# A change to a kernel

A Trainium2 kernel in Tile. Each change is traced through the code before it is run; then its result is given, and at the end why.

## The inputs

From the reference program:

~~~python
kernel_name = 'mk_adaln_d2_jaxref_r8_c3ef0d'
~~~

The reference program's inputs, by name, type and shape:

~~~text
L0_attn_x: float32 [8, 512, 128]
L0_attn_Wqkv: float32 [128, 384]
L0_attn_bqkv: float32 [384]
L0_attn_Wout: float32 [128, 128]
L0_attn_bout: float32 [128]
L0_ffn_w_gate: float32 [352, 128]
L0_ffn_w_up: float32 [352, 128]
L0_ffn_w_down: float32 [128, 352]
L0_c: float32 [8, 128]
L0_wmod: float32 [128, 768]
L1_attn_w_qkv: float32 [384, 128]
L1_attn_b_qkv: float32 [384]
L1_attn_w1_write: float32 [64, 128]
L1_attn_w2_write: float32 [64, 128]
L1_attn_w1_read: float32 [64, 128]
L1_attn_w2_read: float32 [64, 128]
L1_attn_w_out: float32 [128, 128]
L1_attn_b_out: float32 [128]
L1_attn_decay_logits: float32 [16]
L1_attn_bias_scale: float32 [16]
L1_ffn_w1_w: float32 [512, 128]
L1_ffn_w1_s: float32 [512]
L1_ffn_w2_w: float32 [512, 128]
L1_ffn_w2_s: float32 [512]
L1_ffn_h1_w: float32 [512, 512]
L1_ffn_h1_s: float32 [512]
L1_ffn_h2_w: float32 [512, 512]
L1_ffn_h2_s: float32 [512]
L1_ffn_w3_w: float32 [128, 512]
L1_ffn_w3_s: float32 [128]
L1_c: float32 [8, 128]
L1_wmod: float32 [128, 768]
~~~

## The kernel

This version passes the check below. Parts that the changes do not touch are left out, as marked.

~~~python
from contextlib import ExitStack
import numpy as np
import concourse.bass as bass
import concourse.tile as tile
from concourse import mybir
from concourse._compat import with_exitstack
from concourse.masks import make_identity
F32 = mybir.dt.float32
BF16 = mybir.dt.bfloat16
AF = mybir.ActivationFunctionType
ALU = mybir.AluOpType
AX = mybir.AxisListType
PSUM = bass.MemoryType.PSUM
P = 128
B, T, D = 8, 512, 128
NT = T // P
FF0, CH0 = 352, 88
NC0 = FF0 // CH0
FF1 = 512
NC1 = FF1 // P
H, DH, NL = 16, 8, 6
VW = DH + 1
NG = H // 4
KR = DH + NL
NEG = -1.0e30
@with_exitstack
def kernel_body(ctx: ExitStack, tc: tile.TileContext, a: dict, out: bass.AP):
# ... lines 28 to 43 stand in the diff
        return t
    def load_rows(name, n, pool=const):
        return load(name, [P, n], a[name].partition_broadcast(P), nc.scalar, pool)
    X = const.tile([P, B * NT, D], F32, name="X")
    def load_x(b):
        nc.sync.dma_start(
            out=X[:, b * NT : (b + 1) * NT, :],
# ... lines 51 to 57 stand in the diff
    setup = tc.tile_pool(name="setup", bufs=1)
    sp = setup.__enter__()
    cT0 = load("c0T", [P, B], eng=nc.scalar, pool=sp)
    cT1 = load("c1T", [P, B], eng=nc.scalar, pool=sp)
    wmod0 = load("wmod0", [P, 6 * D], eng=nc.scalar, pool=sp)
    wmod1 = load("wmod1", [P, 6 * D], eng=nc.scalar, pool=sp)
    wqkv0 = load("wqkv0", [P, 3 * D], eng=nc.scalar, pool=c0)
    for b in range(1, 4):
        load_x(b)
    bqk0 = load("bqk0", [P, 2], eng=nc.scalar, pool=c0)
    bv0 = load_rows("bv0", D, c0)
    wout0 = load("wout0", [P, D], eng=nc.scalar, pool=c0)
    bout0 = load_rows("bout0", D, c0)
    for b in range(4, B):
        load_x(b)
    wg_raw = load(
        "w_gate", [CH0, NC0, D], a["w_gate"].rearrange("(c p) k -> p c k", p=CH0), pool=c0
    )
    wu_raw = load("w_up", [CH0, NC0, D], a["w_up"].rearrange("(c p) k -> p c k", p=CH0), pool=c0)
    wd_raw = load("w_down", [D, FF0], pool=c0)
    wA = load("wA", [P, 3 * D])
    wB = load("wB", [P, 192])
    wC = load("wC", [P, 64])
    bA = load_rows("bA", 3 * D)
    wo1 = load("wo1", [P, D])
    bo1 = load_rows("bo1", D)
    dec = const.tile([P, H + NG], F32, name="dec")
    nc.scalar.dma_start(out=dec[:, 0:H], in_=a["decay"].partition_broadcast(P))
    nc.scalar.dma_start(out=dec[:, H : H + NG], in_=a["decay_cols"])
    bsc = load_rows("bias_scale", H)
    rowsgn = load("rowsgn", [P, 3])
    w1 = load("w1", [P, FF1])
    w2 = load("w2", [P, FF1])
    scl = load("scl", [P, 4, NC1])
    h1 = load("h1", [P, NC1, FF1], a["h1"].rearrange("(k p) o -> p k o", p=P))
    h2 = load("h2", [P, NC1, FF1], a["h2"].rearrange("(k p) o -> p k o", p=P))
    w3 = load("w3", [P, NC1, D], a["w3"].rearrange("(k p) o -> p k o", p=P))
    w3s = load_rows("w3s", D)
    ident = const.tile([P, P], F32, name="ident")
    make_identity(nc, ident)
    eps = const.tile([P, 1], F32, name="eps")
    nc.gpsimd.memset(eps, 1.0e-5)
    def ln_stats(tag, half):
        n = B * NT // 2
        st = stat.tile([P, n, 6], F32, tag="st", name=f"st_{tag}_{half}")
        mv = stat.tile([P, n, 2], F32, tag="mv", bufs=4, name=f"mv_{tag}_{half}")
        for i in range(n):
            nc.vector.bn_stats(st[:, i, :], X[:, half * n + i, :])
            nc.vector.bn_aggr(mv[:, i, :], st[:, i, :])
        sd = stat.tile([P, n], F32, tag="sd", name=f"sd_{tag}_{half}")
        nc.scalar.activation(sd, mv[:, :, 1], AF.Sqrt, bias=eps[:, 0:1])
        rstd = stat.tile([P, n], F32, tag="rstd", bufs=4, name=f"rstd_{tag}_{half}")
        nc.vector.reciprocal(rstd, sd)
        return mv, rstd
    def ln_norm(pool, tag, stats, b):
        mv, rstd = stats[b // (B // 2)]
# ... lines 114 to 121 stand in the diff
            )
        return n
    def transposed(src, name):
        pt = tp(name)
        for t in range(NT):
            nc.tensor.transpose(pt[:, t * P : (t + 1) * P], src[:, t, :], ident)
        return pt
    stats = [ln_stats("a0", 0), ln_stats("a0", 1)]
    modT = []
    modb = []
    for l, (cT, wmod, chunks) in enumerate(
        ((cT0, wmod0, (2, 3, 4, 5)), (cT1, wmod1, (2, 5)))
    ):
        sc = sp.tile([P, B], F32, name=f"sc{l}")
        nc.scalar.activation(sc, cT, AF.Silu)
        scb = sp.tile([P, B, P], F32, name=f"scb{l}")
        nc.vector.tensor_copy(scb, sc.unsqueeze(2).to_broadcast([P, B, P]))
        pm = mm(f"modT{l}")
        for j in range(6):
            nc.tensor.matmul(
                pm[:, j * B : (j + 1) * B], lhsT=wmod[:, j * D : (j + 1) * D], rhs=sc,
                start=True, stop=True,
            )
        mt = const.tile([P, 6, B], F32, name=f"mt{l}")
        nc.vector.tensor_copy(mt.rearrange("p j b -> p (j b)"), pm[:, : 6 * B])
        for j in (1, 4):
            nc.vector.tensor_scalar_add(mt[:, j, :], mt[:, j, :], 1.0)
        modT.append(mt)
        nch = len(chunks)
        mb = (const if l else c0).tile([P, B, nch, D], F32, name=f"mb{l}")
        for b in range(B):
            pb = mm(f"modb{l}_{b}")
            for i, j in enumerate(chunks):
                nc.tensor.matmul(
                    pb[:, i * D : (i + 1) * D], lhsT=scb[:, b, :],
                    rhs=wmod[:, j * D : (j + 1) * D], start=True, stop=True,
                )
            nc.scalar.copy(mb[:, b].rearrange("p j d -> p (j d)"), pb[:, : nch * D])
        for i in (0, nch - 1):
            g = mb[:, :, i, :]
            ga = sp.tile([P, B, D], F32, tag="ga", name=f"ga{l}_{i}")
            gs = sp.tile([P, B, D], F32, tag="gs", name=f"gs{l}_{i}")
            nc.vector.scalar_tensor_tensor(ga, g, -1.0, g, ALU.mult, ALU.max)
            nc.vector.tensor_scalar_max(ga, ga, 0.25)
            nc.vector.tensor_scalar(gs, g, 0.0, 2.0, ALU.is_ge, ALU.mult)
            nc.vector.scalar_tensor_tensor(g, gs, -1.0, ga, ALU.add, ALU.mult)
        if l == 0:
            nc.vector.tensor_scalar_add(mb[:, :, 2, :], mb[:, :, 2, :], 1.0)
        modb.append(mb)
    setup.__exit__(None, None, None)
    def rows(ap, n):
        return ap.unsqueeze(1).to_broadcast([ap.shape[0], n, D])
    def add_gated_bias(pool, b, gate, bias):
        gb = pool.tile([P, D], F32, tag="gbias", name=f"gbias_{b}")
        nc.gpsimd.tensor_mul(gb, gate, bias)
        xb = X[:, b * NT : (b + 1) * NT, :]
        nc.gpsimd.tensor_add(xb, xb, rows(gb, NT))
    def fp4(pool, src, np_, n, name):
        nb = n // 16
        def t(tag, shape):
            return pool.tile([P, *shape], F32, tag=f"q_{tag}_{n}", name=f"q_{tag}_{name}")[:np_]
        blocks = src.rearrange("p (g k) -> p g k", k=16)
        amax = t("amax", [nb])
        nc.vector.tensor_reduce(amax, blocks, AX.X, ALU.max, apply_absolute_value=True)
        scale = t("scale", [nb])
        nc.vector.tensor_scalar(scale, amax, 1.0 / 6.0, 1e-12, ALU.mult, ALU.max)
        rs = t("rs", [nb])
        nc.vector.reciprocal(rs, scale)
        nc.vector.tensor_scalar_mul(rs, rs, 1.0 - 2.0 ** -24)
        def over(v):
            return v.unsqueeze(2).to_broadcast([np_, nb, 16])
        xn = t("xn", [n])
        nc.gpsimd.tensor_mul(xn.rearrange("p (g k) -> p g k", k=16), blocks, over(rs))
        big = pool.tile([P, n], BF16, tag=f"q_big_{n}", name=f"q_big_{name}")[:np_]
        nc.scalar.activation(big, xn, AF.Abs, scale=2.0 ** 22)
# ... lines 197 to 200 left out
        nc.vector.tensor_mul(xn.rearrange("p (g k) -> p g k", k=16),
                             lv.rearrange("p (g k) -> p g k", k=16), over(scale))
        return xn
    def attention0(pool, b, stats):
        xb = X[:, b * NT : (b + 1) * NT, :]
        n = ln_norm(pool, "a0", stats, b)
        ga = modb[0][:, b, 0, :]
        add_gated_bias(pool, b, ga, bout0)
        wo = pool.tile([P, D], F32, tag="wo", name=f"wo0_{b}")
        nc.gpsimd.tensor_mul(wo, wout0, ga)
        pt = transposed(n, f"n0T_{b}")
        hT = pool.tile([P, T], F32, tag="hT", name=f"hT0_{b}")
        nc.scalar.activation(
            hT, pt, AF.Identity, bias=modT[0][:, 0, b : b + 1], scale=modT[0][:, 1, b : b + 1]
        )
        qT = pool.tile([P, T], F32, tag="qT", name=f"qT_{b}")
        kT = pool.tile([P, T], F32, tag="kT", name=f"kT_{b}")
        pq = mm(f"pq_{b}")
        nc.tensor.matmul(pq, lhsT=wqkv0[:, 0:D], rhs=hT, start=True, stop=True)
        nc.vector.tensor_scalar(qT, pq, bqk0[:, 0:1], D ** -0.5, ALU.add, ALU.mult)
        pk = mm(f"pk_{b}")
        nc.tensor.matmul(pk, lhsT=wqkv0[:, D : 2 * D], rhs=hT, start=True, stop=True)
        nc.scalar.activation(kT, pk, AF.Identity, bias=bqk0[:, 1:2])
        v = pool.tile([P, NT, D], F32, tag="v", name=f"v_{b}")
        pv = mm(f"pv_{b}")
        for t in range(NT):
            nc.tensor.matmul(
                pv[:, t * P : (t + 1) * P], lhsT=hT[:, t * P : (t + 1) * P],
# ... lines 229 to 231 left out
        pT = pool.tile([P, NT, T], F32, tag="pT", name=f"pT_{b}")
        nm = pool.tile([P, NT], F32, tag="nm", name=f"nm_{b}")
        sums = pool.tile([P, NT], F32, tag="sums", name=f"sums_{b}")
        for t in range(NT):
            s = mm(f"s_{b}_{t}")
            nc.tensor.matmul(s, lhsT=qT[:, t * P : (t + 1) * P], rhs=kT, start=True, stop=True)
            nc.vector.tensor_reduce(nm[:, t : t + 1], s, AX.X, ALU.max, negate=True)
            pr = pool.tile([P, T], F32, tag="pr", bufs=3, name=f"pr_{b}_{t}")
            nc.scalar.activation(
                pr, s, AF.Exp, bias=nm[:, t : t + 1], accum_out=sums[:, t : t + 1]
            )
            pt = tp(f"prT_{b}_{t}")
            for k in range(NT):
                nc.tensor.transpose(pt[:, k * P : (k + 1) * P], pr[:, k * P : (k + 1) * P], ident)
            nc.vector.tensor_copy(
                pT[:, :, t * P : (t + 1) * P], pt.rearrange("p (k q) -> p k q", q=P)
# ... lines 248 to 250 left out
        po = acc(f"po_{b}")
        for k in range(NT):
            nc.tensor.matmul(po, lhsT=v[:, k, :], rhs=pT[:, k, :], start=(k == 0), stop=(k == NT - 1))
        oT = pool.tile([P, T], F32, tag="oT", name=f"oT_{b}")
        nc.scalar.copy(oT, po)
        py = acc(f"py_{b}")
        for t in range(NT):
            nc.tensor.matmul(
                py[:, t * P : (t + 1) * P], lhsT=oT[:, t * P : (t + 1) * P], rhs=wo,
                start=True, stop=True,
            )
        for t in range(NT):
            nc.vector.scalar_tensor_tensor(
                xb[:, t, :], py[:, t * P : (t + 1) * P], rs[:, t : t + 1], xb[:, t, :],
                ALU.mult, ALU.add,
            )
    nstats = []
    with tc.tile_pool(name="p_a0", bufs=2) as pool:
        for b in range(B):
            attention0(pool, b, stats)
            if b % (B // 2) == B // 2 - 1:
                nstats.append(ln_stats("f0", b // (B // 2)))
    stats = nstats
    def ffn0(pool, b, stats, wgT, wuT, wdT):
        xb = X[:, b * NT : (b + 1) * NT, :]
        n = ln_norm(pool, "f0", stats, b)
# ... lines 277 to 281 left out
        pt = transposed(q.rearrange("p (t d) -> p t d", d=D), f"q0T_{b}")
        hT = pool.tile([P, T], F32, tag="hT", name=f"hqT_{b}")
        nc.scalar.copy(hT, pt)
        y = pool.tile([P, NT, FF0], F32, tag="y", name=f"y_{b}")
        for t in range(NT):
            pg, pu = mm(f"pg_{b}_{t}"), mm(f"pu_{b}_{t}")
            x_t = hT[:, t * P : (t + 1) * P]
# ... lines 289 to 295 left out
        yT = pool.tile([CH0, NC0, T], F32, tag="yT", name=f"yT_{b}")
        po = acc(f"pd_{b}")
        for t in range(NT):
            pt = tp(f"yTp_{b}_{t}")
            for c in range(NC0):
                nc.tensor.transpose(pt[:CH0, c * P : (c + 1) * P], q[:, t, c, :], ident)
            nc.scalar.copy(
                yT[:, :, t * P : (t + 1) * P], pt[:CH0].rearrange("p (c q) -> p c q", q=P)
            )
            for c in range(NC0):
                nc.tensor.matmul(
                    po[:, t * P : (t + 1) * P], lhsT=yT[:, c, t * P : (t + 1) * P],
                    rhs=wd[:, c, :], start=(c == 0), stop=(c == NC0 - 1),
                )
        nc.vector.tensor_add(xb, xb, po.rearrange("p (t d) -> p t d", d=D))
    nstats = []
    with tc.tile_pool(name="p_f0", bufs=2) as pool:
# ... lines 313 to 315 left out
        for raw, dst, name in ((wg_raw, wgT, "wg"), (wu_raw, wuT, "wu")):
            q = fp4(pool, raw.rearrange("p c k -> p (c k)"), CH0, NC0 * D, name)
            pt = tp(f"{name}T")
            for c in range(NC0):
                nc.tensor.transpose(
                    pt[:, c * CH0 : (c + 1) * CH0], q[:, c * D : (c + 1) * D], ident[:CH0, :CH0]
                )
            nc.scalar.copy(dst, pt[:, :FF0])
        q = fp4(pool, wd_raw, D, FF0, "wd")
        pt = tp("wdT")
        for c in range(NC0):
            nc.tensor.transpose(pt[:CH0, c * D : (c + 1) * D], q[:, c * CH0 : (c + 1) * CH0], ident)
        nc.scalar.copy(wdT.rearrange("p c d -> p (c d)"), pt[:CH0])
        for b in range(B):
            ffn0(pool, b, stats, wgT, wuT, wdT)
            if b % (B // 2) == B // 2 - 1:
                nstats.append(ln_stats("a1", b // (B // 2)))
    stats = nstats
    layer0.__exit__(None, None, None)
    banks.__exit__(None, None, None)
    def lines_setup(pool):
        e = pool.tile([P, H + NG], F32, tag="dec_e", bufs=1, name="dec_e")
        nc.scalar.activation(e, dec, AF.Exp, scale=-1.0)
        nc.vector.tensor_scalar_add(e, e, 1.0)
        nc.vector.reciprocal(e, e)
        nc.vector.tensor_scalar_max(e, e, 2.0 ** -63)
        lnd = pool.tile([P, H + NG], F32, tag="lnd", bufs=1, name="lnd")
# ... lines 343 to 359 stand in the diff
        )
        nc.vector.tensor_scalar_max(df, df, 0.0)
        dk = pool.tile([P, NG, T], F32, tag="dk", bufs=1, name="dk")
        dq = pool.tile([P, NG, P], F32, tag="dq", bufs=1, name="dq")
        for g in range(NG):
            nc.scalar.activation(dk[:, g, :384], io, AF.Exp, scale=lnd[:, H + g : H + g + 1])
            nc.scalar.activation(dq[:, g, :], iq, AF.Exp, scale=lnd[:, H + g : H + g + 1])
        nc.vector.tensor_copy(dk[:, :, 384:], rowsgn[:, 2:3].unsqueeze(1).to_broadcast([P, NG, P]))
        wdiag = pool.tile([P, H, P], F32, tag="wdiag", bufs=1, name="wdiag")
        for h in range(H):
            nc.scalar.activation(wdiag[:, h, :], df, AF.Exp, scale=lnd[:, h : h + 1])
        nc.gpsimd.affine_select(
            out=wdiag, in_=wdiag, compare_op=ALU.is_gt, fill=0.0, base=0,
            pattern=[[0, H], [-1, P]], channel_multiplier=1,
        )
        bqs = pool.tile([P, D], F32, tag="bqs", bufs=1, name="bqs")
        nc.vector.tensor_scalar_mul(bqs, bA[:, 0:D], DH ** -0.5)
        packs = {}
        for i in range(2):
            for name in ("q", "k"):
                pk = pool.tile(
# ... lines 381 to 392 stand in the diff
        n = ln_norm(pool, "a1", stats, b)
        ga = modb[1][:, b, 0, :]
        add_gated_bias(pool, b, ga, bo1)
        st["wo", b] = wo = pool.tile([P, D], F32, tag="wo", name=f"wo1_{b}")
        nc.gpsimd.tensor_mul(wo, wo1, ga)
        yield
        pt = transposed(n, f"n1T_{b}")
        hT = pool.tile([P, T + 1], F32, tag="hT", bufs=1, name=f"hT1_{b}")
        nc.vector.memset(hT[:, 0:1], 0.0)
        nc.scalar.activation(
            hT[:, 1:], pt, AF.Identity,
            bias=modT[1][:, 0, b : b + 1], scale=modT[1][:, 1, b : b + 1],
        )
# ... lines 406 to 421 stand in the diff
        ln = pool.tile([P, nln, NL], F32, tag="ln", bufs=1, name=f"ln_{b}")
        m2 = pool.tile([P, nln, NL], F32, tag="m2", bufs=1, name=f"m2_{b}")
        for dst, u, w in ((ln, p1, p2), (m2, p2, p1)):
            for i, at, num in ((0, 0, 3), (1, 3, 2), (2, 5, 1)):
                nc.gpsimd.tensor_mul(
                    dst[:, :, at : at + num],
                    u[:, :, i : i + 1].to_broadcast([P, nln, num]),
                    w[:, :, i + 1 : 4],
# ... lines 430 to 438 stand in the diff
            )
            nc.vector.tensor_add(
                kp[:, t, :, NL:KR], heads(pa[:, D : 2 * D]), heads(bA[:, D : 2 * D])
            )
            nc.vector.tensor_add(
                vp[:, t, : H * VW].rearrange("p (h e) -> p h e", e=VW)[:, :, 0:DH],
# ... lines 445 to 569 stand in the diff
                for j in range(4):
                    h = 4 * g + j
# ... lines 572 to 578 stand in the diff
        if g == 0:
            st["o", b] = pool.tile([P, NT, D], F32, tag="o", bufs=2, name=f"o1_{b}")
        o, po = st["o", b], st["po", b, g]
        og = pool.tile([P, NT, P], F32, tag="og", bufs=1, name=f"og_{b}_{g}")
        nc.scalar.copy(og.rearrange("p t q -> p (t q)"), po)
        yield
        pt = transposed(og, f"ogT_{b}_{g}").rearrange("p (r e) -> p r e", e=32)
        rs = pool.tile([P, NT * 4], F32, tag="rs", name=f"rs1_{b}_{g}")
        nc.vector.reciprocal(rs, pt[:, :, DH])
        nc.vector.tensor_mul(
            o[:, :, g * 32 : (g + 1) * 32].rearrange("p t (j e) -> p t j e", e=DH),
            pt[:, :, 0:DH].rearrange("p (t j) e -> p t j e", t=NT),
            rs.rearrange("p (t j) -> p t j", t=NT).unsqueeze(3).to_broadcast([P, NT, 4, DH]),
        )
        yield
        if g == NG - 1:
            xb = X[:, b * NT : (b + 1) * NT, :]
            pt = transposed(o, f"o1T_{b}")
# ... lines 597 to 679 stand in the diff
            g1 = pool.tile([P, HB, NC1, T], F32, tag="g1", bufs=1, name=f"g1_{half}")
            for i in range(HB):
                b = half * HB + i
                n = ln_norm(pool, "f1", stats, b)
                pt = transposed(n, f"n3T_{b}")
                hT = pool.tile([P, T], F32, tag="hT", name=f"hT3_{b}")
                nc.scalar.activation(
                    hT, pt, AF.Identity,
                    bias=modT[1][:, 3, b : b + 1], scale=modT[1][:, 4, b : b + 1],
                )
                for c in range(NC1):
                    pg, pu = mm(f"pg1_{b}_{c}"), mm(f"pu1_{b}_{c}")
                    cols = slice(c * P, (c + 1) * P)
                    nc.tensor.matmul(pg, lhsT=w1[:, cols], rhs=hT, start=True, stop=True)
                    nc.tensor.matmul(pu, lhsT=w2[:, cols], rhs=hT, start=True, stop=True)
                    sg = pool.tile([P, T], F32, tag="silu", name=f"silu1_{b}_{c}")
                    nc.scalar.activation(sg, pg, AF.Silu, scale=scl[:, 0, c : c + 1])
                    nc.vector.scalar_tensor_tensor(
                        g1[:, i, c, :], pu, scl[:, 1, c : c + 1], sg, ALU.mult, ALU.mult
                    )
            for i in range(HB):
                b = half * HB + i
                xb = X[:, b * NT : (b + 1) * NT, :]
                gs = pool.tile([P, D], F32, tag="gs", name=f"gs3_{b}")
                nc.gpsimd.tensor_mul(gs, w3s, modb[1][:, b, 1, :])
                wb = pool.tile([P, NC1, D], F32, tag="wb", name=f"w3b_{b}")
                nc.gpsimd.tensor_mul(wb, w3, rows(gs, NC1))
                src = g1[:, i]
                for l, w in enumerate((h1, h2)):
                    g = pool.tile([P, NC1, T], F32, tag=f"g{l + 2}", name=f"g{l + 2}_{b}")
                    for c in range(NC1):
                        ph = mm(f"ph{l}_{b}_{c}")
                        for k in range(NC1):
                            nc.tensor.matmul(
                                ph, lhsT=w[:, k, c * P : (c + 1) * P], rhs=src[:, k, :],
                                start=(k == 0), stop=(k == NC1 - 1),
                            )
                        nc.scalar.activation(
                            g[:, c, :], ph, AF.Gelu, scale=scl[:, 2 + l, c : c + 1]
                        )
                    src = g
                py = acc(f"py3_{b}")
                for t in range(NT):
                    for k in range(NC1):
                        nc.tensor.matmul(
                            py[:, t * P : (t + 1) * P], lhsT=src[:, k, t * P : (t + 1) * P],
                            rhs=wb[:, k, :], start=(k == 0), stop=(k == NC1 - 1),
                        )
                nc.vector.tensor_add(xb, xb, py.rearrange("p (t d) -> p t d", d=D))
                nc.sync.dma_start(out=out[b].rearrange("(t p) d -> p t d", p=P), in_=xb)
# ... lines 730 to 737 stand in the diff
    return {
        "x": f["L0_attn_x"],
        "wqkv0": f["L0_attn_Wqkv"],
        "bqk0": f["L0_attn_bqkv"][: 2 * D].reshape(2, D).T,
        "bv0": f["L0_attn_bqkv"][2 * D :],
        "wout0": f["L0_attn_Wout"],
        "bout0": f["L0_attn_bout"],
        "w_gate": f["L0_ffn_w_gate"],
        "w_up": f["L0_ffn_w_up"],
        "w_down": f["L0_ffn_w_down"],
        "c0T": f["L0_c"].T,
        "wmod0": f["L0_wmod"],
        "c1T": f["L1_c"].T,
        "wmod1": f["L1_wmod"],
        "wA": f["L1_attn_w_qkv"].T,
        "bA": f["L1_attn_b_qkv"],
        "wC": f["L1_attn_w1_write"].T,
        "wB": np.concatenate(
            [f["L1_attn_w1_read"].T, f["L1_attn_w2_write"].T, f["L1_attn_w2_read"].T], axis=1
        ),
        "wo1": f["L1_attn_w_out"].T,
        "bo1": f["L1_attn_b_out"],
        "decay": f["L1_attn_decay_logits"],
        "decay_cols": np.repeat(f["L1_attn_decay_logits"].reshape(NG, 4), 32, axis=1).T,
        "bias_scale": f["L1_attn_bias_scale"],
        "rowsgn": np.stack(
            [v.ravel() for v in (sign, line, head)], axis=1
        ),
        "w1": f["L1_ffn_w1_w"].T,
        "w2": f["L1_ffn_w2_w"].T,
        "h1": f["L1_ffn_h1_w"].T,
        "h2": f["L1_ffn_h2_w"].T,
        "w3": f["L1_ffn_w3_w"].T,
# ... lines 771 to 775 left out
def kernel(**inputs):
# ... lines 777 to 786 left out
    out = nc.dram_tensor("out_x", (B, T, D), F32, kind="ExternalOutput").ap()
# ... lines 788 to 791 left out
~~~

## The check

Each version is built for the chip and then run in the instruction-level simulator with its race detector on. The run must end, and the outputs must be finite and agree with the reference within bounds. A version can fail by a data race, a semaphore race, a deadlock, NaN or inf, wrong values, a read of memory that it has not written, or a refusal by the build. The simulator fills memory that was never written with NaN and refuses most reads of bytes that still belong to an earlier tile. Tile gives a tile its slot at its first write; tiles of one tag take their slots in the order in which the code first writes them, while other ready work may be reordered; a deadlock over slots is found when the kernel is built.

## Change 1, to the kernel above

~~~diff
--- before.py
+++ after.py
@@ -28,16 +28,15 @@
     nc = tc.nc
     const = ctx.enter_context(tc.tile_pool(name="const", bufs=1))
     stat = ctx.enter_context(tc.tile_pool(name="stat", bufs=2))
-    ps = ctx.enter_context(tc.tile_pool(name="ps", bufs=2, space=PSUM))
-    four = None
+    four, tps = None, 2
     def mm(name):
         return four.tile([P, 512], F32, tag="mm", bufs=4, name=name)
-    def quad(name):
-        return four.tile([P, 4, 512], F32, tag="quad", bufs=1, name=name)
+    def pair(tag, bufs, name):
+        return four.tile([P, 2, 512], F32, tag=tag, bufs=bufs, name=name)
     def tp(name):
-        return ps.tile([P, 512], F32, tag="tp", bufs=2, name=name)
+        return four.tile([P, 512], F32, tag="tp", bufs=tps, name=name)
     def acc(name):
-        return ps.tile([P, 512], F32, tag="acc", bufs=2, name=name)
+        return four.tile([P, 512], F32, tag="acc", bufs=2, name=name)
     def load(name, shape, src=None, eng=None, pool=const):
         t = pool.tile(shape, F32, name=f"c_{name}")
         (eng or nc.sync).dma_start(out=t, in_=a[name] if src is None else src)
@@ -51,7 +50,7 @@
             in_=a["x"][b].rearrange("(t p) d -> p t d", p=P),
         )
     load_x(0)
-    banks = tc.tile_pool(name="ps_l0", bufs=4, space=PSUM)
+    banks = tc.tile_pool(name="ps_l0", bufs=2, space=PSUM)
     four = banks.__enter__()
     layer0 = tc.tile_pool(name="layer0", bufs=1)
     c0 = layer0.__enter__()
@@ -114,8 +113,20 @@
         n = pool.tile(
             [P, NT, D], F32, tag="n", bufs=1 if tag == "a1" else 2, name=f"n_{tag}_{b}"
         )
+        if tag == "a1":
+            i = (b % (B // 2)) * NT
+            nb = stat.tile([P, NT], F32, tag="nb", name=f"nb_{b}")
+            nc.vector.scalar_tensor_tensor(
+                nb, mv[:, i : i + NT, 0], -1.0, rstd[:, i : i + NT], ALU.mult, ALU.mult
+            )
         for t in range(NT):
             i = (b % (B // 2)) * NT + t
+            if tag == "a1":
+                nc.scalar.activation(
+                    n[:, t, :], X[:, b * NT + t, :], AF.Identity, bias=nb[:, t : t + 1],
+                    scale=rstd[:, i : i + 1],
+                )
+                continue
             nc.vector.tensor_scalar(
                 n[:, t, :], X[:, b * NT + t, :], mv[:, i, 0:1], rstd[:, i : i + 1],
                 ALU.subtract, ALU.mult,
@@ -343,17 +354,17 @@
         nc.scalar.activation(lnd, e, AF.Ln)
         nc.vector.tensor_tensor(lnd, lnd, dec, ALU.min)
         nc.vector.tensor_scalar_mul(lnd[:, H:], lnd[:, H:], rowsgn[:, 1:2])
-        io = pool.tile([P, 384], F32, tag="pT", bufs=8, name="io")
+        io = pool.tile([P, 2, T], F32, tag="pr", bufs=4, name="io")[:, 0, :384]
         nc.gpsimd.iota(
             io, pattern=[[-1, 384]], base=384, channel_multiplier=0,
             allow_small_or_imprecise_dtypes=True,
         )
-        iq = pool.tile([P, P], F32, tag="pT", bufs=8, name="iq")
+        iq = pool.tile([P, 2, T], F32, tag="pr", bufs=4, name="iq")[:, 0, :P]
         nc.gpsimd.iota(
             iq, pattern=[[1, P]], base=0, channel_multiplier=0,
             allow_small_or_imprecise_dtypes=True,
         )
-        df = pool.tile([P, P], F32, tag="pT", bufs=8, name="df")
+        df = pool.tile([P, 2, T], F32, tag="pr", bufs=4, name="df")[:, 0, :P]
         nc.gpsimd.iota(
             df, pattern=[[-1, P]], base=0, channel_multiplier=1,
             allow_small_or_imprecise_dtypes=True,
@@ -381,12 +392,21 @@
                     [P, NT, H, 32], F32, tag=f"pack_{name}{i}", bufs=1, name=f"pack_{name}{i}"
                 )
                 nc.gpsimd.memset(pk, 0.0)
+                if name == "k":
+                    nc.gpsimd.memset(pk[:, :, :, KR : KR + 1], 1.0)
                 packs[name, i] = pk
             pk = pool.tile([P, NT, H * VW + 32 - VW], F32, tag=f"pack_v{i}", bufs=1, name=f"pack_v{i}")
             nc.gpsimd.memset(pk, 1.0)
             packs["v", i] = pk
         return dk, dq, wdiag, bqs, packs
-    UNITS = (((0, 0), (1, P)), ((2, 0),), ((3, 0),))
+    UNITS = (((3, 0),), ((2, 0), (0, 3 * P)), ((1, 0),))
+    def rsqrt(out, tmp, v):
+        nc.scalar.activation(tmp, v, AF.Ln)
+        nc.scalar.activation(out, tmp, AF.Exp, scale=-0.5)
+        nc.gpsimd.tensor_mul(tmp, out, out)
+        nc.gpsimd.tensor_mul(tmp, tmp, v)
+        nc.gpsimd.tensor_scalar(tmp, tmp, -0.5, 1.5, ALU.mult, ALU.add)
+        nc.gpsimd.tensor_mul(out, out, tmp)
     def front1(pool, st, b, stats, bqs, packs):
         xb = X[:, b * NT : (b + 1) * NT, :]
         qp, kp, vp = (packs[name, b % 2] for name in "qkv")
@@ -406,16 +426,23 @@
         yield
         pw = pool.tile([P, 2, NT, 2 * H * 4], F32, tag="pw", bufs=1, name=f"pw_{b}")
         heads = lambda ap: ap.rearrange("p (h e) -> p h e", e=DH)
-        for t in range(NT):
-            cur = hT[:, 1 + t * P : 1 + (t + 1) * P]
-            pb = acc(f"pb_{b}_{t}")
-            nc.tensor.matmul(
-                pb[:, 0:64], lhsT=hT[:, t * P : (t + 1) * P], rhs=wC, start=True, stop=True
-            )
-            nc.tensor.matmul(pb[:, 64:256], lhsT=cur, rhs=wB, start=True, stop=True)
-            nc.scalar.copy(pw[:, :, t, :], pb[:, 0:256].rearrange("p (i r) -> p i r", i=2))
-            if t % 2:
-                yield
+        for half in range(2):
+            pb = tp(f"pb_{b}_{half}")
+            for i in range(2):
+                t, at = 2 * half + i, 256 * i
+                nc.tensor.matmul(
+                    pb[:, at : at + 64], lhsT=hT[:, t * P : (t + 1) * P], rhs=wC,
+                    start=True, stop=True,
+                )
+                nc.tensor.matmul(
+                    pb[:, at + 64 : at + 256], lhsT=hT[:, 1 + t * P : 1 + (t + 1) * P], rhs=wB,
+                    start=True, stop=True,
+                )
+            nc.scalar.copy(
+                pw[:, :, 2 * half : 2 * half + 2, :],
+                pb.rearrange("p (t i r) -> p i t r", t=2, i=2),
+            )
+            yield
         nln = NT * 2 * H
         p1 = pw[:, 0].rearrange("p t (r e) -> p (t r) e", e=4)
         p2 = pw[:, 1].rearrange("p t (r e) -> p (t r) e", e=4)
@@ -430,9 +457,24 @@
                 )
             yield
         nc.gpsimd.tensor_sub(ln, ln, m2)
+        nc.scalar.activation(m2, ln, AF.Square)
+        ss = pool.tile([P, nln], F32, tag="ss", bufs=1, name=f"ss_{b}")
+        nc.vector.tensor_reduce(ss, m2, AX.X, ALU.add)
+        nc.vector.tensor_scalar_max(ss, ss, 1e-24)
+        lg = pool.tile([P, nln], F32, tag="lg", bufs=1, name=f"lg_{b}")
+        rn = pool.tile([P, NT, 2, H], F32, tag="rn", bufs=1, name=f"rn_{b}")
+        rv = rn.rearrange("p t w h -> p (t w h)")
+        rsqrt(rv, lg, ss)
+        yield
+        nc.gpsimd.tensor_mul(
+            rn[:, :, 1, :], rn[:, :, 1, :], bsc.unsqueeze(1).to_broadcast([P, NT, H])
+        )
+        yield
+        lnv = ln.rearrange("p (t w h) e -> p t w h e", t=NT, w=2)
+        over = lambda w: rn[:, :, w, :].unsqueeze(3).to_broadcast([P, NT, H, NL])
         for t in range(NT):
             cur = hT[:, 1 + t * P : 1 + (t + 1) * P]
-            pa = acc(f"pa_{b}_{t}")
+            pa = tp(f"pa_{b}_{t}")
             nc.tensor.matmul(pa[:, : 3 * D], lhsT=cur, rhs=wA, start=True, stop=True)
             nc.vector.scalar_tensor_tensor(
                 qp[:, t, :, NL:KR], heads(pa[:, 0:D]), DH ** -0.5, heads(bqs), ALU.mult, ALU.add
@@ -445,125 +487,126 @@
                 heads(pa[:, 2 * D : 3 * D]), heads(bA[:, 2 * D : 3 * D]),
             )
             if t == 1:
-                nc.scalar.activation(m2, ln, AF.Square)
-                ss = pool.tile([P, nln], F32, tag="ss", bufs=1, name=f"ss_{b}")
-                nc.vector.tensor_reduce(ss, m2, AX.X, ALU.add)
-                nc.vector.tensor_scalar_max(ss, ss, 1e-24)
+                nc.gpsimd.tensor_mul(kp[:, :, :, 0:NL], lnv[:, :, 0], over(0))
+                nc.gpsimd.tensor_mul(qp[:, :, :, 0:NL], lnv[:, :, 1, :, ::-1], over(1))
             yield
-        lg = pool.tile([P, nln], F32, tag="lg", bufs=1, name=f"lg_{b}")
-        nc.scalar.activation(lg, ss, AF.Ln)
-        rn = pool.tile([P, NT, 2, H], F32, tag="rn", bufs=1, name=f"rn_{b}")
-        rv = rn.rearrange("p t w h -> p (t w h)")
-        nc.scalar.activation(rv, lg, AF.Exp, scale=-0.5)
-        nc.gpsimd.tensor_mul(lg, rv, rv)
-        nc.gpsimd.tensor_mul(lg, lg, ss)
-        nc.gpsimd.tensor_scalar(lg, lg, -0.5, 1.5, ALU.mult, ALU.add)
-        nc.gpsimd.tensor_mul(rv, rv, lg)
-        nc.gpsimd.tensor_mul(
-            rn[:, :, 1, :], rn[:, :, 1, :], bsc.unsqueeze(1).to_broadcast([P, NT, H])
-        )
-        yield
-        lnv = ln.rearrange("p (t w h) e -> p t w h e", t=NT, w=2)
-        over = lambda w: rn[:, :, w, :].unsqueeze(3).to_broadcast([P, NT, H, NL])
-        nc.gpsimd.tensor_mul(kp[:, :, :, 0:NL], lnv[:, :, 0], over(0))
-        nc.gpsimd.tensor_mul(qp[:, :, :, 0:NL], lnv[:, :, 1, :, ::-1], over(1))
-        yield
-    def prep1(pool, st, b, g, packs, dk, dq):
-        qp, kp = packs["q", b % 2], packs["k", b % 2]
-        pq, pk = tp(f"pqT_{b}_{g}"), tp(f"pkT_{b}_{g}")
-        for src, dst in ((qp, pq), (kp, pk)):
-            for t in range(NT):
-                nc.tensor.transpose(
-                    dst[:, t * P : (t + 1) * P],
-                    src[:, t, 4 * g : 4 * g + 4, :].rearrange("p h e -> p (h e)"), ident,
-                )
-        qT = pool.tile([P, T], F32, tag="qT", name=f"q1T_{b}_{g}")
-        nc.scalar.copy(qT, pq)
-        kT = pool.tile([P, T], F32, tag="kT", name=f"k1T_{b}_{g}")
-        nc.scalar.activation(kT, pk, AF.Copy, scale=rowsgn[:, 0:1])
-        qd = pool.tile([P, NT, P], F32, tag="qd", name=f"qd_{b}_{g}")
+    def prep_q(pool, st, b, g, packs, dq):
+        pt = tp(f"pqT_{b}_{g}")
+        turned(pt, packs["q", b % 2], g)
+        qT = pool.tile([P, T], F32, tag="qT", bufs=1, name=f"q1T_{b}_{g}")
+        nc.scalar.copy(qT, pt)
+        st["qT", b, g], st["qd", b, g] = qT, decayed(pool, "qd", qT, dq, b, g)
+    def turned(pt, src, g):
+        for t in range(NT):
+            nc.tensor.transpose(
+                pt[:, t * P : (t + 1) * P],
+                src[:, t, 4 * g : 4 * g + 4, :].rearrange("p h e -> p (h e)"), ident,
+            )
+    def decayed(pool, tag, qT, dq, b, g):
+        qd = pool.tile([P, NT, P], F32, tag=tag, name=f"{tag}_{b}_{g}")
         nc.gpsimd.tensor_mul(
             qd, qT.rearrange("p (t q) -> p t q", q=P),
             dq[:, g, :].unsqueeze(1).to_broadcast([P, NT, P]),
         )
-        kd = []
-        for t in range(NT):
-            kd.append(
-                pool.tile([P, (t + 1) * P], F32, tag=f"kd{t}", name=f"kd{t}_{b}_{g}")
+        return qd
+    def prep_k(pool, st, b, g, packs, dk):
+        pt = tp(f"pkT_{b}_{g}")
+        turned(pt, packs["k", b % 2], g)
+        kT = pool.tile([P, T], F32, tag="kT", bufs=1, name=f"k1T_{b}_{g}")
+        nc.scalar.activation(kT, pt, AF.Copy, scale=rowsgn[:, 0:1])
+        kd = [None] * NT
+        for t in (3, 2, 0, 1):
+            kd[t] = pool.tile(
+                [P, (t + 1) * P], F32, tag=f"kd{t}", bufs=3, name=f"kd{t}_{b}_{g}"
             )
             nc.gpsimd.tensor_mul(kd[t], kT[:, : (t + 1) * P], dk[:, g, 384 - t * P :])
-        st["prep", b, g] = qT, kT, qd, kd
-    def lines1(pool, st, b, g, wdiag):
-        qT, kT = st["prep", b, g][:2]
-        pi = quad(f"pi_{b}_{g}")
+        st["kT", b, g], st["kd", b, g] = kT, kd
+    def prep_m(pool, st, b, g, packs, dq):
+        pt = tp(f"pmT_{b}_{g}")
+        turned(pt, packs["q", b % 2], g)
+        mT = pool.tile([P, T], F32, tag="mT", bufs=1, name=f"m1T_{b}_{g}")
+        nc.scalar.copy(mT, pt)
+        st["qm", b, g] = decayed(pool, "qm", mT, dq, b, g)
+    def lines1(st, b, g, i):
+        qT, kT = st["qT", b, g], st["kT", b, g]
+        st["pi", b, g, i] = pi = pair("px", 2, f"pi_{b}_{g}_{i}")
         for t in range(NT):
             tile_t = slice(t * P, (t + 1) * P)
-            for j in range(4):
-                rl = slice(32 * j, 32 * j + NL)
+            for j in range(2):
+                rl = slice(32 * (2 * i + j), 32 * (2 * i + j) + NL)
                 nc.tensor.matmul(
                     pi[:, j, tile_t], lhsT=qT[rl, tile_t], rhs=kT[rl, tile_t],
                     start=True, stop=True,
                 )
-        st["bias", b, g] = bias = pool.tile([P, 4, NT, P], F32, tag="bias", name=f"bias_{b}_{g}")
-        for j in range(4):
+    def bias1(pool, st, b, g, i, wdiag):
+        pi = st["pi", b, g, i]
+        st["bias", b, g, i] = bias = pool.tile(
+            [P, 2, NT, P], F32, tag="bias", bufs=5, name=f"bias_{b}_{g}_{i}"
+        )
+        for j in range(2):
             nc.vector.tensor_mul(
                 bias[:, j], pi[:, j].rearrange("p (t k) -> p t k", k=P),
-                wdiag[:, 4 * g + j, :].unsqueeze(1).to_broadcast([P, NT, P]),
+                wdiag[:, 4 * g + 2 * i + j, :].unsqueeze(1).to_broadcast([P, NT, P]),
             )
             nc.gpsimd.affine_select(
                 out=bias[:, j], in_=bias[:, j], compare_op=ALU.is_ge, fill=NEG, base=0,
                 pattern=[[0, NT], [-1, P]], channel_multiplier=1,
             )
-    def scores1(st, b, g, u):
-        qT, kT, qd, kd = st["prep", b, g]
-        st["s", b, g, u] = s = quad(f"s1_{b}_{g}_{u}")
+    def scores1(st, b, g, u, i):
+        st["s", b, g, u, i] = s = pair("px", 2, f"s1_{b}_{g}_{u}_{i}")
         for t, at in UNITS[u]:
-            for j in range(4):
-                rk = slice(32 * j, 32 * j + KR)
+            for j in range(2):
+                rk = slice(32 * (2 * i + j), 32 * (2 * i + j) + KR)
                 nc.tensor.matmul(
-                    s[:, j, at : at + (t + 1) * P], lhsT=qd[rk, t, :], rhs=kd[t][rk, :],
-                    start=True, stop=True,
-                )
-    def softmax1(pool, st, b, g, u, i):
-        s, bias, unit, two = st["s", b, g, u], st["bias", b, g], UNITS[u], slice(2 * i, 2 * i + 2)
-        if i == 0:
-            st["pr", b, g, u] = (
-                pool.tile([P, 4, T], F32, tag="pr", name=f"pr1_{b}_{g}_{u}"),
-                pool.tile([P, 2, 4], F32, tag="nm", bufs=4, name=f"nm1_{b}_{g}_{u}"),
-            )
-        pr, nm = st["pr", b, g, u]
+                    s[:, j, at : at + (t + 1) * P], lhsT=st["qd", b, g][rk, t, :],
+                    rhs=st["kd", b, g][t][rk, :], start=True, stop=True,
+                )
+    def maxima1(st, b, g, u, i, packs):
+        s, bias, unit = st["s", b, g, u, i], st["bias", b, g, i], UNITS[u]
+        t = unit[0][0]
         if len(unit) == 2:
-            diag = s[:, two].rearrange("p j (n c) -> p j n c", c=2 * P)[:, :, :, 0:P]
-            nc.vector.tensor_add(diag, diag, bias[:, two, 0:2, :])
+            diag, tiles = s[:, :, t * P :], bias[:, :, t::-t, :]
+            diag = diag.rearrange("p j (n c) -> p j n c", c=P)
         else:
-            t = unit[0][0]
-            diag = s[:, two, t * P : (t + 1) * P]
-            nc.vector.tensor_add(diag, diag, bias[:, two, t, :])
-        for n, (t, at) in enumerate(unit):
-            end = at + (t + 1) * P
-            nc.vector.tensor_reduce(nm[:, n, two], s[:, two, at:end], AX.X, ALU.max, negate=True)
-        for j in (2 * i, 2 * i + 1):
-            for n, (t, at) in enumerate(unit):
-                end = at + (t + 1) * P
-                nc.scalar.activation(
-                    pr[:, j, at:end], s[:, j, at:end], AF.Exp, bias=nm[:, n, j : j + 1]
-                )
-    def width1(u):
+            diag, tiles = s[:, :, t * P : (t + 1) * P], bias[:, :, t, :]
+        nc.vector.tensor_add(diag, diag, tiles)
+        h = 4 * g + 2 * i
+        for t, at in unit:
+            nc.vector.tensor_reduce(
+                packs["q", b % 2][:, t, h : h + 2, KR], s[:, :, at : at + (t + 1) * P], AX.X,
+                ALU.max, negate=True,
+            )
+    def bank2(st, b, g, u, i):
+        st["p", b, g, u, i] = p = pair("py", 1, f"s2_{b}_{g}_{u}_{i}")
+        bias = st["bias", b, g, i]
+        for j in range(2):
+            for n, (t, at) in enumerate(UNITS[u]):
+                nc.tensor.matmul(
+                    p[:, j, at + t * P : at + (t + 1) * P], lhsT=bias[:, j, t, :], rhs=ident,
+                    is_transpose=True, start=(n == 0), stop=False, skip_group_check=True,
+                )
+    def scores2(st, b, g, u, i):
+        p = st["p", b, g, u, i]
+        for t, at in UNITS[u]:
+            for k in range(t + 1):
+                for j in range(2):
+                    rk = slice(32 * (2 * i + j), 32 * (2 * i + j) + KR + 1)
+                    nc.tensor.matmul(
+                        p[:, j, at + k * P : at + (k + 1) * P],
+                        lhsT=st["kd", b, g][t][rk, k * P : (k + 1) * P],
+                        rhs=st["qm", b, g][rk, t, :], start=False, stop=True,
+                        skip_group_check=True,
+                    )
+    def exp1(pool, st, b, g, u, i):
         t, at = UNITS[u][-1]
-        return at + (t + 1) * P
-    def turn1(pool, st, b, g, u, j):
-        pr, width = st["pr", b, g, u][0], width1(u)
-        pt = tp(f"pr1T_{b}_{g}_{u}_{j}")
-        for c in range(0, width, P):
-            nc.tensor.transpose(pt[:, c : c + P], pr[:, j, c : c + P], ident)
-        pT = pool.tile([P, T], F32, tag="pT", bufs=8, name=f"p1T_{b}_{g}_{u}_{j}")
-        st["pT", b, g, u, j] = pT, pt
-    def turned1(st, b, g, u, j):
-        pT, pt = st["pT", b, g, u, j]
-        nc.scalar.copy(pT[:, : width1(u)], pt[:, : width1(u)])
+        end = at + (t + 1) * P
+        st["pr", b, g, u, i] = pr = pool.tile(
+            [P, 2, T], F32, tag="pr", bufs=4, name=f"pr1_{b}_{g}_{u}_{i}"
+        )
+        nc.scalar.activation(pr[:, :, :end], st["p", b, g, u, i][:, :, :end], AF.Exp)
     def values1(st, b, g, u, packs):
         if u == 0:
-            st["po", b, g] = acc(f"po1_{b}_{g}")
+            st["po", b, g] = four.tile([P, 512], F32, tag="po", bufs=1, name=f"po1_{b}_{g}")
         po, vp = st["po", b, g], packs["v", b % 2]
         for t, at in UNITS[u]:
             for k in range(t + 1):
@@ -572,7 +615,7 @@
                     nc.tensor.matmul(
                         po[32 * j : 32 * j + 32, t * P : (t + 1) * P],
                         lhsT=vp[:, k, h * VW : h * VW + 32],
-                        rhs=st["pT", b, g, u, j][0][:, at + k * P : at + (k + 1) * P],
+                        rhs=st["pr", b, g, u, j // 2][:, j % 2, at + k * P : at + (k + 1) * P],
                         start=(k == 0), stop=(k == t),
                     )
     def outcome1(pool, st, b, g):
@@ -597,83 +640,76 @@
             oT = pool.tile([P, T], F32, tag="oT", bufs=1, name=f"o1Ts_{b}")
             nc.scalar.copy(oT, pt)
             yield
-            py = acc(f"py1_{b}")
+            py = tp(f"py1_{b}")
             for t in range(NT):
                 nc.tensor.matmul(
                     py[:, t * P : (t + 1) * P], lhsT=oT[:, t * P : (t + 1) * P], rhs=st["wo", b],
                     start=True, stop=True,
                 )
             nc.vector.tensor_add(xb, xb, py.rearrange("p (t d) -> p t d", d=D))
-            yield
+            yield "done"
+    def tables():
+        return nc.scalar.preload_act_table_set("natural_log_exp_and_others")
     def attention1(pool, stats, dk, dq, wdiag, bqs, packs):
         st = {}
         groups = [(b, g) for b in range(B) for g in range(NG)]
-        go = lambda gen: next(gen, None)
-        first = front1(pool, st, 0, stats, bqs, packs)
-        for _ in first:
+        front = ended = iter(())
+        def at(n):
+            return groups[n] if 0 <= n < len(groups) else None
+        for _ in front1(pool, st, 0, stats, bqs, packs):
             pass
-        prep1(pool, st, 0, 0, packs, dk, dq)
-        lines1(pool, st, 0, 0, wdiag)
-        front = ended = iter(())
-        for at, (b, g) in enumerate(groups):
-            before = groups[at - 1] if at else None
-            after = groups[at + 1] if at + 1 < len(groups) else None
-            if g == 0:
-                for _ in front:
-                    pass
-                front = front1(pool, st, b + 1, stats, bqs, packs) if b + 1 < B else iter(())
-            scores1(st, b, g, 0)
-            if before:
-                values1(st, *before, 2, packs)
-                ended = outcome1(pool, st, *before)
-                go(ended)
-            if after and after[0] == b:
-                prep1(pool, st, *after, packs, dk, dq)
-            softmax1(pool, st, b, g, 0, 0)
-            softmax1(pool, st, b, g, 0, 1)
-            go(front)
-            for u in (1, 2, 3):
-                now = (b, g, u)
-                if u < 3:
-                    scores1(st, *now)
-                elif after:
-                    if after[0] != b:
-                        for _ in front:
-                            pass
-                        prep1(pool, st, *after, packs, dk, dq)
-                    lines1(pool, st, *after, wdiag)
-                go(ended)
-                past = (b, g, u - 1)
-                turn1(pool, st, *past, 0)
-                turned1(st, *past, 0)
-                turn1(pool, st, *past, 1)
-                turned1(st, *past, 1)
-                if u < 3:
-                    softmax1(pool, st, *now, 0)
-                turn1(pool, st, *past, 2)
-                turned1(st, *past, 2)
-                turn1(pool, st, *past, 3)
-                if u < 3:
-                    softmax1(pool, st, *now, 1)
-                turned1(st, *past, 3)
-                if u > 1:
-                    values1(st, b, g, u - 2, packs)
-                go(front)
-        values1(st, *groups[-1], 2, packs)
-        for _ in outcome1(pool, st, *groups[-1]):
+        for n in range(-2, len(groups) + 1):
+            past, second, first, new = (at(n + i) for i in range(-1, 3))
+            if n % NG == NG - 1 and n // NG + 2 < B:
+                front = front1(pool, st, n // NG + 2, stats, bqs, packs)
+            for s in range(8):
+                if s == 0 and second:
+                    prep_m(pool, st, *second, packs, dq)
+                elif s in (1, 5, 6, 7):
+                    next(front, None)
+                elif s == 3 and new:
+                    prep_q(pool, st, *new, packs, dq)
+                elif s == 4 and new:
+                    prep_k(pool, st, *new, packs, dk)
+                if s in (2, 5, 6, 7):
+                    next(ended, None)
+                i = s % 2
+                two = (*second, s // 2 - 1, 1 - i) if second and s > 1 else None
+                if two:
+                    bank2(st, *two)
+                if s < 6 and first:
+                    scores1(st, *first, s // 2, i)
+                elif s > 5 and new:
+                    lines1(st, *new, i)
+                if two:
+                    scores2(st, *two)
+                    exp1(pool, st, *two)
+                if s < 6 and first:
+                    maxima1(st, *first, s // 2, i, packs)
+                elif s > 5 and new:
+                    bias1(pool, st, *new, i, wdiag)
+                if s == 0 and past:
+                    values1(st, *past, 2, packs)
+                    ended = outcome1(pool, st, *past)
+                    next(ended)
+                elif s in (4, 6) and second:
+                    values1(st, *second, s // 2 - 2, packs)
+        for _ in ended:
             pass
+    tps = 1
     with (
         tc.tile_pool(name="ps_a1", bufs=1, space=PSUM) as four,
         tc.tile_pool(name="p_a1", bufs=2) as pool,
     ):
-        tables = lines_setup(pool)
-        nc.scalar.preload_act_table_set("natural_log_exp_and_others")
+        ready = lines_setup(pool)
+        tc.keep_in_program_order(tables())
         with tc.manual_schedule():
-            attention1(pool, stats, *tables)
+            attention1(pool, stats, *ready)
+    tps = 2
     stats = [ln_stats("f1", 0), ln_stats("f1", 1)]
     HB = B // 2
     with (
-        tc.tile_pool(name="ps_f1", bufs=4, space=PSUM) as four,
+        tc.tile_pool(name="ps_f1", bufs=2, space=PSUM) as four,
         tc.tile_pool(name="p_f1", bufs=2) as pool,
     ):
         for half in range(2):
@@ -730,8 +766,8 @@
 def _layout(i):
     f = {k: np.asarray(v) for k, v in i.items()}
     sign, line, head = (np.zeros((4, 32), np.float32) for _ in range(3))
-    head[:, NL:KR] = 1.0
-    sign[:, NL:KR] = 1.0
+    head[:, NL : KR + 1] = 1.0
+    sign[:, NL : KR + 1] = 1.0
     sign[:, :NL] = np.array([1, -1, 1, 1, -1, 1], np.float32)
     line[:, :NL] = 1.0
     cols = lambda v: v.reshape(NC1, P).T
~~~

### Trace

**Step 1. The hunks in order.**
- Pools: `ps` is gone. `tp` (bufs `tps`) and `acc` (2) move into `four`, and `pair` replaces `quad`.
- `ps_l0` default bufs becomes 2.
- `ln_norm` gets an ACT path for "a1", with a `nb` tile.
- `io`, `iq` and `df` move from tag `pT` to `pr` (4 slots).
- Pack k gets 1.0 in column KR. `UNITS` is reordered, and `rsqrt` is a new helper.
- `front1`: `pb` and `pa` use `tp`, and the norm work moves ahead of the `pa` loop.
- `prep1` splits into `prep_q`, `prep_k` and `prep_m`. `bias1`, `maxima1` and `bank2`/`scores2`/`exp1` are new. `values1` reads `pr` directly.
- `outcome1`: `py` uses `tp`.
- `attention1` is a three-group pipeline with eight steps per trip.
- `tps` is 1 around a1, and `ps_f1` has bufs 2.
- `_layout`: head and sign cover column KR.

**Step 2. PSUM banks.** Layer 0 and f1 use mm 4 + tp 2 + acc 2 = 8. In a1, px is 2×2 = 4, py 2, po 1 and tp 1, so 8 of 8. No a1 code calls `mm` or `acc`. The space fits.

**Step 3. Does the single `tp` bank block?** Each user (`prep_q`, `prep_k`, `prep_m`, `pb`, `pa`, `transposed` in `front1` and `outcome1`, `py`) emits its reader before its next yield or return. No second `tp` is opened in between.

**Step 4. Unit layout.** Unit 1 is (2,0),(0,384). Its diagonals are at 256 and 384, so `s[:, :, t * P :]` holds both blocks, and `t::-t` with t=2 picks tiles 2 and 0. Unit 0 fills 512 columns, and unit 2 fills 256. The shapes agree.

**Step 5. Values through row KR.** `kp` column KR is 1, and `sign` keeps it. `line` is 0 there, so `dk` is exp(0)=1 up to column 384, and `head` gives 1 after it. `dq` is 1. `maxima1` writes minus the maximum into `qp` column KR, and `prep_m` transposes it afterwards. The product adds -max. `scores1` uses only KR rows, so old maxima do not enter. The values are sound.

**Step 6. Accumulation in `bank2`.** The first transpose has `start=True` and clears its bank's bits. The second writes other columns with the bit clear, so it overwrites. The Trainium skill (PSUM) states that an fp32 transpose sets the bits on its outputs, so `scores2` adds on the diagonals and overwrites elsewhere before the exp. For each j the bank is separate, so the two row tiles of a pair do not share one.

**Step 7. Slot counts in the pipeline.** Trip n has past=n-1, second=n, first=n+1, new=n+2.
- kd: new, first and second are live, 3 of 3.
- qd: first and new, 2 of 2. qm: 2 slots, one in use.
- bias: at s=6 the four older tiles plus new i=0 make 5. At s=7 the sixth follows `bank2(second,2,0)`, which is emitted before `bias1`, and that ends the older tile.
- pr: `exp1` at s=2,3 makes unit 0 and at s=4,5 unit 1. `values1` unit 0 is at s=4, so at most 4 are live.
- po: the last read is `next(ended)` at s=0, and the next write is at s=4.

**Step 8. Front against packs.** `front1` yields 12 times: wo, hT, two halves, two line loops, rsqrt, bias scale, four `pa`. Calls come at s=1,5,6,7. For b=2 it starts at n=3, so `pa` runs at n=5. The last `vp` read for b=0 is at n=4 s=0. Group 8 becomes new at n=6, after the front has ended. The packs are safe.

**Step 9. Which other tiles does the front open early?** Its first segment ends with `st["wo", b] = wo = pool.tile([P, D], F32, tag="wo", ...)` and `nc.gpsimd.tensor_mul(wo, wo1, ga)`. The pool has bufs=2.
- wo(0) is written before the loop, and wo(1) at n=-1 s=1.
- wo(2) is written at n=3 s=1, since `n % NG == NG - 1` and 3//4+2=2.
- wo(0) is read by `py1_0`. Group 3 becomes `past` at n=4: og at s=0, ogT at s=2, oT at s=5, `py` at s=6.

So the third wo needs a slot while both are held. It waits on a PE matmul emitted more than a trip later.

**Step 10. Can that wait be met?** GpSimd stands at the wo(2) write. Behind it in GpSimd order, at n=3 s=3, is `decayed(pool, "qd", ...)` for new = group 5, and at s=4 its `kd` multiplies. At n=4 s=0, PE has `scores1(st, *first, 0, 0)` with first = group 5, and it reads `st["qd", b, g]` and `kd`. The `py1_0` matmul follows at s=6 on the same PE. The cycle is: wo(2) waits on py1_0, py1_0 stands behind scores1(group 5), scores1 waits on qd(5), and qd(5) stands behind wo(2). `attention1` runs under `tc.manual_schedule()`, whose name says the written order is kept.

**Step 11. Did the old order have the same wait without the cycle?** There, wo(2) was also written before `py1_0`, at group 4. But `prep1` for group 5 was emitted before the first `go(front)`, and `lines1` on PE needs only qT and kT. `scores1` of group 4 used kd and qd made earlier. Nothing on PE ahead of `py1_0` needed later GpSimd work, so the wait cleared. The new order puts GpSimd products for the next scores behind wo(2), and a whole trip of PE work before py.

**Step 12. Remaining places.** `nb` is written on Vector before ACT reads it, as (x·rstd − mean·rstd). `rsqrt` writes `tmp` before reading it. `yield "done"` has no effect. `hT` and `pw` (bufs 1) have their readers before the next front.

**Step 13. Weighing.** Banks, values and packs close. The wo tag does not: three tiles overlap on two slots, and the release lies behind work that the blocked queue must produce. With order kept per engine, the forecast is a slot deadlock found at build. The remaining doubt is whether the scheduler may move the qd multiply ahead of the wo(2) write.

Verdict before the run: it deadlocks (chance of passing: 13 in 100).

### Result

The version deadlocked.

~~~text
DeadlockException: Deadlock detected!
Tile wo1_2_3411 (needed by I-3412, InstTensorTensor from kernel.py::417) is waiting for a slot of tag 'wo' of pool 'p_a1' (bufs=2); all of that tag's slots are held by wo1_0_2404, wo1_1_2546.
If the tiles on a line above must be live at the same time, raise bufs= for their tag or give some of them another tag.
  line 824, in kernel: with tile.TileContext(nc) as tc:
~~~

## Trying a fix

Steps 9 and 10 found this fault: tag 'wo' of p_a1 has bufs=2, held by wo1_0 and wo1_1, while wo1_2 is written at n=3, before py1_0 is emitted at n=4. A third slot keeps the early front; delaying the multiply would disturb it.

~~~diff
--- before.py
+++ after.py
@@ -414,5 +414,5 @@
         ga = modb[1][:, b, 0, :]
         add_gated_bias(pool, b, ga, bo1)
-        st["wo", b] = wo = pool.tile([P, D], F32, tag="wo", name=f"wo1_{b}")
+        st["wo", b] = wo = pool.tile([P, D], F32, tag="wo", bufs=3, name=f"wo1_{b}")
         nc.gpsimd.tensor_mul(wo, wo1, ga)
         yield
~~~

With three slots, wo1_2 needs no release. wo1_3 comes at n=7, after py1_0 at n=4 has freed the first slot, and later batches repeat that spacing. The cost is 512 bytes per partition; the printed tiles of the change take about 5 KiB less than those they replace, so space should hold. A wrong value or race hidden behind the build stop remains the main risk. Chance of passing: 82 in 100.

The patched version passed the check.

The run confirms that a third `wo` slot lets the build order the instructions, and the check found no race or wrong value behind the stop; the patched version was not run on a chip. The patch cures the fault at its source, the slot count, and adds no ordering. It gives up 512 bytes per partition and no overlap of the change. No other printed tag needs the same mend.

## Why change 1 failed

The check's text gives the deciding rule: a tile takes its slot at its first write, so with every slot of its tag held that write waits, and work kept in order behind it waits too.

Before the change the same early write was harmless. Nothing on PE ahead of `py1_0` needed GpSimd work behind that write: `scores1` of group 4 used products already made, and `scores1` of group 5 came after `py1_0`.

On a chip. The build stops while the instructions are being ordered, so no program exists and nothing reaches a chip.

The trace in hindsight. The forecast was right, and by the real cause. Step 9 decided it by placing the two ends of the wait in the loop; step 10 closed the cycle, and step 11 correctly named the old protection.

Step 1 is false in "a three-group pipeline": the loop names four, `past, second, first, new`.

Step 10 rested partly on a guess, the meaning of `tc.manual_schedule()` taken from its name. The result removes step 13's doubt whether the scheduler might move the `qd` multiply ahead and escape: the build stopped. The slot counts in step 7 hold on recount, and the patched version, which changes only the `wo` count, passed with them. No second fault showed.

To carry over. When a software pipeline is deepened or its prefetch starts earlier, list each tile the prefetch writes and count how many of its tag are alive until their last reader, against `bufs`. If the count is over, check whether work queued behind the blocked write feeds the last reader that must free a slot, or anything kept in order ahead of that reader on its engine.
